# A change to a kernel

A Trainium2 kernel in raw Bass. Each change is traced through the code before it is run; then its result is given, and at the end why.

## The inputs

From the reference program:

~~~python
kernel_name = 'mk_flamingo_gated_d1_seqx_r8_6bb5d5'
~~~

The reference program's inputs, by name, type and shape:

~~~text
x: float32 [64, 128, 128]
ctx_1024: float32 [64, 77, 128]
mask_1x1xSxS2_ik0: int32 [1, 1, 128, 77]
g_xattn: float32 [1]
g_ffn: float32 [1]
L0_xattn_Wq: float32 [8, 8]
L0_xattn_Wk: float32 [8, 8]
L0_xattn_Wv: float32 [8, 8]
L0_xattn_Wo: float32 [128, 128]
L0_xattn_bo: float32 [128]
L0_ffn_shared_w1: float32 [256, 128]
L0_ffn_shared_w2: float32 [128, 256]
L0_ffn_expert_w1: float32 [8, 256, 128]
L0_ffn_expert_w2: float32 [8, 128, 256]
L0_ffn_router_w: float32 [8, 128]
L0_ffn_ln_gamma: float32 [128]
L0_ffn_ln_beta: float32 [128]
~~~

## The kernel

This version passes the check below. Parts that the changes do not touch are left out, as marked.

~~~python
import numpy as np
import concourse.bass as bass
from concourse import mybir
from contextlib import ExitStack
FP32 = mybir.dt.float32
BF16 = mybir.dt.bfloat16
I32 = mybir.dt.int32
FP32R = mybir.dt.float32r
ALU = mybir.AluOpType
ACT = mybir.ActivationFunctionType
AX = mybir.AxisListType
P = 128
B, SQ, D = 64, 128, 128
SK = 77
H = 16
HD = D // H
GH = 4
G = H // GH
GR = P // G
GK = GH * SK
SP = SK + 1
CH = 3
CR = GH * SP // CH
PIECES = 6
QB = 4
NQ = B // QB
XC = 8
QUANT = 14
E, F = 8, 256
FB = F // P
NE = E + 1
EPS = 1e-5
TOKENS = B * SQ
REGION = TOKENS + P
ROW = D + 4
NT = -(-(TOKENS // P + E - 1) // 12) * 12
LG = 384
RK = LG + 4 * 8
TOT = RK + 4 * 8
PARTS = 3
MR = P - SK
PAYS = 4
SLOTS = 6
NG = NT // 2 // SLOTS
MASKED = -1e20
BANK = 512
def ge(eng, sem, value):
    if not isinstance(value, int) or value > 0:
        eng.wait_ge(sem, value)
def build(nc, A):
    ctx = ExitStack()
    with ctx:
        def sb(name, shape, dt=FP32):
            return ctx.enter_context(nc.sbuf_tensor(name, shape, dt))
        def sem(name):
            return ctx.enter_context(nc.semaphore(name))
        PS = ctx.enter_context(nc.psum_tensor("PS", [P, 8, BANK], FP32))
        X = sb("X", [P, B, ROW])
        ctxq = sb("ctxq", [CR, 2, QB, CH, D])
        own = sb("own", [CR, CH, GR])
        ident = sb("ident", [P, P])
        identb = sb("identb", [P, P], BF16)
        ones = sb("ones", [P, P])
# ... lines 64 to 79 left out
        MT = sb("MT", [P, P])
        WVO = sb("WVO", [P, D])
# ... lines 82 to 84 left out
        tgf = sb("tgf", [P, 1])
        bo = sb("bo", [P, D])
        gamma = sb("gamma", [P, 1])
        beta = sb("beta", [P, 1])
        w1n = sb("w1n", [P, NE, FB, D])
        w2n = sb("w2n", [P, NE, F])
        wabs = sb("wabs", [P, NE, FB])
        half = sb("half", [P, NE, FB])
        nhalf = sb("nhalf", [P, NE, FB])
        wabs2 = sb("wabs2", [P, NE])
        half2 = sb("half2", [P, NE])
        nhalf2 = sb("nhalf2", [P, NE])
        rw = sb("rw", [E, D])
        carrier = sb("carrier", [P, 1])
        RWT = sb("RWT", [P, E])
        st = sb("st", [P, B, 6])
        mv = sb("mv", [P, B, 2])
        ve = sb("ve", [P, B])
        sd = sb("sd", [P, B])
        rstd = sb("rstd", [P, B])
        nmr = sb("nmr", [P, B])
        xn = sb("xn", [P, QB, D])
        hx = sb("hx", [P, QB, D])
        bo_part = sb("bo_part", [P, 3, D], BF16)
        bo_rest = sb("bo_rest", [P, D])
        bo3 = sb("bo3", [P, D], BF16)
        xT = sb("xT", [P, 2, QB * P])
        ctxp = sb("ctxp", [SK, QB, D])
        ctxT = sb("ctxT", [P, QB * SK])
        kp = sb("kp", [P, QB, SK])
        kbd = sb("kbd", [P, 2, QB, GH, SP])
        vm = sb("vm", [CR, 2, CH, G, GR])
        nm = sb("nm", [P, 2, H])
        nm_rest = sb("nm_rest", [P, H])
        nm3 = sb("nm3", [P, PARTS * H], BF16)
        shared = sb("shared", [P, 2 * G * CH * P])
        PT = shared[0:CR, :].rearrange("p (s g c) -> p s g c", s=2, g=G)
        rinv = sb("rinv", [P, P])
        oT = sb("oT", [P, P])
        lg = sb("lg", [P, B, E])
        lmax = sb("lmax", [P, B])
        eq = sb("eq", [P, QB, E])
        rank = sb("rank", [P, E])
        best = sb("best", [P, B])
        gate = sb("gate", [P, QB, E])
        zeroq = sb("zeroq", [P, QB])
        place = sb("place", [P, QB, E])
# ... lines 132 to 141 left out
        trib = sb("trib", [P, P], BF16)
        onesb = sb("onesb", [P, P], BF16)
        eqb = sb("eqb", [P, B, E], BF16)
        region0 = sb("region0", [P, NE])
# ... lines 146 to 161 left out
        xh = sb("xh", [P, 2, 2, D])
        hT = sb("hT", [P, 2, 2 * P])
        h1s = shared[:, 0:4 * F].rearrange("p (s f c) -> p s f c", s=2, f=FB)
        h1r = shared[:, 4 * F:8 * F].rearrange("p (s a f c) -> p s a f c", s=2, a=2, f=FB)
        res = sb("res", [P, SLOTS, 2, D])
        W2T = sb("W2T", [P, NE, FB, P])
        neg = sb("neg", [P, F])
        W1T = sb("W1T", [P, NE, FB, P], BF16)
        tin = sb("tin", [P, SLOTS, 2, ROW])
        rest = sb("rest", [P, 2 * P])
        hpart = sb("hpart", [P, 2, 3, 2 * P], BF16)
        x_in = [sem(f"x_in{c}") for c in range(XC)]
        qk_in, w_in, ffw_in = sem("qk_in"), sem("w_in"), sem("ffw_in")
        masks_early, qk_ready, MT_psum, MT_copied = (sem(x) for x in ("masks_early", "qk_ready", "MT_psum", "MT_copied"))
        pairs_ready, lists_ready = sem("pairs_ready"), sem("lists_ready")
        ctx_in = [sem("ctx_in0"), sem("ctx_in1")]
        ctx_zeroed = sem("ctx_zeroed")
        pool_c, dve_c = sem("pool_step"), sem("dve_step")
        consts_ready, var_ready, sd_ready, stats_ready = (sem(x) for x in ("consts_ready", "var_ready", "sd_ready", "stats_ready"))
        tanh_ready, bd_ready, wo_psum, wo_copied = (sem(x) for x in ("tanh_ready", "bd_ready", "wo_psum", "wo_copied"))
        wvo_psum, quantised, wT_psum, wT_copied = (sem(x) for x in ("wvo_psum", "quantised", "wT_psum", "wT_copied"))
        bo_ready, top_ready, gexp_ready = (sem(x) for x in ("bo_ready", "top_ready", "gexp_ready"))
        xn_ready, vm_ready = sem("xn_ready"), sem("vm_ready")
        xT_psum, xT_copied = sem("xT_psum"), sem("xT_copied")
        ctxT_psum, ctxT_copied, ctxp_in = sem("ctxT_psum"), sem("ctxT_copied"), sem("ctxp_in")
        kp_psum, kp_copied, kbd_ready = sem("kp_psum"), sem("kp_copied"), sem("kbd_ready")
        maskpad_ready = sem("maskpad_ready")
        maskT_psum, maskT_copied = sem("maskT_psum"), sem("maskT_copied")
        scores_ready, max_ready = sem("scores_ready"), sem("max_ready")
        split_step, nm_split = sem("split_step"), sem("nm_split")
        nmT_psum, moving_ready = sem("nmT_psum"), sem("moving_ready")
        shifted, exp_done = sem("shifted"), sem("exp_done")
        pv_done, o_ready, proj_done, x1_done = sem("pv_done"), sem("o_ready"), sem("proj_done"), sem("x1_done")
        x1_stats, rinv_done = sem("x1_stats"), sem("rinv_done")
        h_ready, hT_psum, hT_copied, logits_done = sem("h_ready"), sem("hT_psum"), sem("hT_copied"), sem("logits_done")
        aggregated, logits_kept = sem("aggregated"), sem("logits_kept")
        root_step = sem("root_step")
        eq_ready, ranks_psum, pos_ready, tables_ready = (sem(x) for x in ("eq_ready", "ranks_psum", "pos_ready", "tables_ready"))
        rw_psum, rw_copied = sem("rw_psum"), sem("rw_copied")
        thresholds_ready, w2_scaled = sem("thresholds_ready"), sem("w2_scaled")
        sorted_out = [sem(f"sorted_out{k}") for k in range(PAYS)]
        pads_out, carried = sem("pads_out"), sem("carried")
        tile_in = [sem(f"tile_in{k}") for k in range(SLOTS)]
        xh_ready, tileT_psum, tileT_copied, h_part, split_done = (sem(x) for x in ("xh_ready", "tileT_psum", "tileT_copied", "h_part", "split_done"))
        zs_psum, zr_psum, silu_done, y_psum, y_sum, res_ready = (sem(x) for x in ("zs_psum", "zr_psum", "silu_done", "y_psum", "y_sum", "res_ready"))
        out_done = [sem(f"out_done{k}") for k in range(SLOTS)]
        block = ctx.enter_context(nc.Block())
        N_W = 8
        FIRST = B // XC
        @block.sync
        def _(sp):
            def load_x(c):
                n = B // XC
                sp.dma_start(X[:, c * n:(c + 1) * n, 0:D],
                             A["x"][c * n:(c + 1) * n].rearrange("b q d -> q b d")).then_inc(x_in[c], 16)
            def load_ctx(q, s):
                ge(sp, vm_ready, QB * (q - 1))
                for i in range(GH):
                    row, end = i * SP, i * SP + SK
                    while row < end:
                        c = row // CR
                        stop = min(end, (c + 1) * CR)
                        k = row - i * SP
                        sp.dma_start(ctxq[row - c * CR:stop - c * CR, s, :, c, :],
                                     A["ctx"][bass.ds(q * QB, QB), k:k + stop - row].rearrange("b k d -> k b d")).then_inc(ctx_in[s], 16)
                        row = stop
            def load_ctxp(q):
                ge(sp, ctxT_psum, q)
                sp.dma_start(ctxp[:], A["ctx"][q * QB:(q + 1) * QB].rearrange("b k d -> k b d")).then_inc(ctxp_in, 16)
# ... lines 231 to 256 left out
            sp.wait_ge(pads_out, 16 * NE)
            def group(g, first=False):
                for k in range(SLOTS):
                    if not first:
                        sp.wait_ge(out_done[k], 32 * g)
                    for a in range(2):
                        row = sp.value_load(tile_row[0:1, bass.ds((g * SLOTS + k) * 2 + a, 1)], min_val=0, max_val=E * REGION)
                        sp.dma_start(tin[:, k, a, :], A["rows"][bass.ds(row, P), :]).then_inc(tile_in[k], 16)
            group(0, True)
            with sp.Fori(0, NG - 1) as gi:
                group(gi + 1)
# ... lines 268 to 270 left out
        def _(pool):
            n = [0]
            def step(ins):
                n[0] += 1
                ins.then_inc(pool_c, 1)
                pool.wait_ge(pool_c, n[0])
            def band(t, pattern, base_lo, base_hi, cm):
                step(nc.gpsimd.affine_select(out=t, in_=t, compare_op=ALU.is_ge, fill=0.0, base=base_lo,
                                             pattern=pattern, channel_multiplier=cm))
                step(nc.gpsimd.affine_select(out=t, in_=t, compare_op=ALU.is_ge, fill=0.0, base=base_hi,
                                             pattern=[[-s, c] for s, c in pattern], channel_multiplier=-cm))
            step(nc.gpsimd.memset(ident[:], 0.0))
            step(nc.gpsimd.affine_select(out=ident[:], in_=ident[:], compare_op=ALU.not_equal, fill=1.0,
                                         base=0, pattern=[[-1, P]], channel_multiplier=1))
            step(nc.gpsimd.memset(headsel[:], 1.0))
            band(headsel[:], [[-HD, H], [0, HD]], 0, HD - 1, 1)
            step(nc.gpsimd.memset(onesb[:], 1.0))
            step(nc.gpsimd.tensor_copy(identb[:], ident[:]))
            step(nc.gpsimd.memset(maskpad[:], 0.0))
            pool.sem_inc(masks_early, 1)
            step(nc.gpsimd.memset(ctxq[:], 0.0))
            pool.sem_inc(ctx_zeroed, 1)
            step(nc.gpsimd.memset(kbd[:], 0.0))
            step(nc.gpsimd.tensor_tensor(rowsel[:], headsel[:, 0:GH, 0], headsel[:, GH:2 * GH, 0], ALU.add))
            for g in (2, 3):
                step(nc.gpsimd.tensor_tensor(rowsel[:], rowsel[:], headsel[:, g * GH:(g + 1) * GH, 0], ALU.add))
            step(nc.gpsimd.memset(vm[:], 0.0))
            step(nc.gpsimd.memset(own[:], 1.0))
# ... lines 299 to 302 left out
            def expand_keys(b):
                q, j = b // QB, b % QB
                pool.wait_ge(kp_copied, q + 1)
                ge(pool, shifted, 2 * (b - 2 * QB) + 2)
                nc.gpsimd.tensor_tensor(kbd[:, q % 2, j, :, 0:SK], kp[:, j].unsqueeze(1).broadcast_to([P, GH, SK]),
                                        rowsel[:].unsqueeze(2).broadcast_to([P, GH, SK]), ALU.mult).then_inc(kbd_ready, 1)
# ... lines 309 to 314 left out
            for part_ in range(PARTS):
                step(nc.gpsimd.affine_select(out=pairs, in_=pairs, compare_op=ALU.not_equal, fill=1.0,
                                             base=-part_ * H, pattern=[[-1, H], [0, SK]], channel_multiplier=1))
            pool.sem_inc(pairs_ready, 1)
            def build_lists():
                step(nc.gpsimd.affine_select(out=trib[:], in_=onesb[:], compare_op=ALU.is_ge, fill=0.0, base=-1,
                                             pattern=[[1, P]], channel_multiplier=-1))
                for i in range(E):
                    step(nc.gpsimd.memset(rank[:, i:i + 1], float(E - i)))
                for i in range(NE):
                    step(nc.gpsimd.memset(region0[:, i:i + 1], float(i * REGION)))
                step(nc.gpsimd.iota(num_i[:], pattern=[[1, NT]], base=0, channel_multiplier=0))
                step(nc.gpsimd.tensor_copy(num[:], num_i[:]))
                step(nc.gpsimd.iota(tok_i[:], pattern=[[SQ, B]], base=0, channel_multiplier=1))
                step(nc.gpsimd.tensor_copy(X[:, :, D + 3:ROW].bitcast(I32), tok_i[:].unsqueeze(2)))
                step(nc.gpsimd.memset(padding[:], 0.0))
                step(nc.gpsimd.memset(padding[:, ROW - 1:ROW].bitcast(I32), TOKENS))
                pool.sem_inc(lists_ready, 1)
            def two_heads(t, chunk, group_):
                return bass.AP(t.tensor, t.offset, [list(t.ap[0]), [chunk + HD, CH], [group_, G], [1, 2 * HD]])
            def make_vm(b):
                q, j = b // QB, b % QB
                if j == 0:
                    pool.wait_ge(ctx_in[q % 2], 16 * PIECES * (q // 2 + 1))
                ge(pool, pv_done, b - 1)
                nc.gpsimd.tensor_tensor(two_heads(vm[:, b % 2], P, GR), two_heads(ctxq[:, q % 2, j], D, GR),
                                        two_heads(own[:], GR, 0), ALU.mult).then_inc(vm_ready, 1)
            def split_max(b):
                pool.wait_ge(max_ready, 2 * b + 2)
                ge(pool, nmT_psum, b)
                nc.gpsimd.tensor_copy(nm3[:, 0:H], nm[:, b % 2]).then_inc(split_step, 1)
                pool.wait_ge(split_step, 3 * b + 1)
                nc.gpsimd.tensor_tensor(nm_rest[:], nm[:, b % 2], nm3[:, 0:H], ALU.subtract).then_inc(split_step, 1)
                pool.wait_ge(split_step, 3 * b + 2)
                nc.gpsimd.tensor_copy(nm3[:, H:2 * H], nm_rest[:]).then_inc(split_step, 1)
                pool.wait_ge(split_step, 3 * b + 3)
                nc.gpsimd.tensor_tensor(nm3[:, 2 * H:3 * H], nm_rest[:], nm3[:, H:2 * H], ALU.subtract).then_inc(nm_split, 1)
            def root(q, part_):
                of = slice(q * QB, (q + 1) * QB)
                if part_ == 0:
                    pool.wait_ge(aggregated, QB * (q + 1))
                for k, (to, in0, in1, op) in enumerate((
                        (veq[:], mv[:, of, 1], var_scale[:], ALU.mult), (veq[:], veq[:], var_add[:], ALU.add),
                        (invq[:], veq[:], mhalf[:], ALU.pow), (sdq[:], invq[:], invq[:], ALU.mult),
                        (sdq[:], sdq[:], veq[:], ALU.mult), (sdq[:], sdq[:], mhalf[:], ALU.mult),
                        (sdq[:], sdq[:], threehalf[:], ALU.add), (X[:, of, D], invq[:], sdq[:], ALU.mult),
                        (X[:, of, D + 1], mv[:, of, 0], X[:, of, D], ALU.mult), (X[:, of, D + 1], X[:, of, D + 1], minus[:], ALU.mult))):
                    if (k >= 4) == part_:
                        nc.gpsimd.tensor_tensor(to, in0, in1, op).then_inc(root_step, 1)
                        pool.wait_ge(root_step, 10 * q + k + 1)
            def row_of(idx):
                return bass.IndirectOffsetOnAxis(ap=idx.bitcast(mybir.dt.uint32), axis=0)
            def store_rows(b):
                pool.wait_ge(pos_ready, b // QB + 1)
                nc.gpsimd.indirect_dma_start(out=A["rows"][:, :], out_offset=row_of(pos_i[:, b:b + 1]),
                                             in_=X[:, b, :], in_offset=None).then_inc(sorted_out[b % PAYS], 16)
            for b in range(B + 3):
                q, j = b // QB, b % QB
                if j == 0 and q >= 2:
                    root(q - 2, 1)
                if 1 <= b < B + 1:
                    make_vm(b - 1)
                if b >= 1 and b + QB - 1 < B:
                    expand_keys(b + QB - 1)
                if j == 3 and q >= 1:
                    root(q - 1, 0)
                if q >= 4:
                    store_rows(b - 4 * QB)
                if b < B:
                    split_max(b)
                if b == 0:
                    build_lists()
            root(NQ - 1, 0)
            root(NQ - 1, 1)
            for b in range(B - 4 * QB + 3, B):
                store_rows(b)
            def carry(n):
                pool.wait_ge(carried, n + 1)
                nc.gpsimd.tensor_tensor(carrier[:], rank[:, 0:1], rank[:, 0:1], ALU.add).then_inc(carried, 1)
            nc.gpsimd.memset(carrier[:], 0.0).then_inc(carried, 1)
            def group(g):
                for k in range(SLOTS):
                    pool.wait_ge(res_ready, g * SLOTS + k + 1)
                    carry(g * SLOTS + k)
                    for a in range(2):
                        nc.gpsimd.indirect_dma_start(out=A["out"].rearrange("b q d -> (b q) d"),
                                                     out_offset=row_of(tin[:, k, a, ROW - 1:ROW]),
                                                     in_=res[:, k, a, :], in_offset=None,
                                                     bounds_check=TOKENS - 1, oob_is_err=False).then_inc(out_done[k], 16)
            with pool.Fori(0, NG) as gi:
                group(gi)
        @block.vector
        def _(dve):
            n = [0]
            def step(ins, signal=None):
                if signal is not None:
                    ins.then_inc(signal, 1)
                    dve.wait_ge(signal, 1)
                    return
                n[0] += 1
                ins.then_inc(dve_c, 1)
                dve.wait_ge(dve_c, n[0])
            def gather_stats(lo, hi):
                for b in range(lo, hi):
                    if b % (B // XC) == 0:
                        dve.wait_ge(x_in[b // (B // XC)], 16)
                    ins = nc.vector.bn_stats(st[:, b, :], X[:, b, 0:D])
                step(ins)
                for b in range(lo, hi):
                    ins = nc.vector.bn_aggr(mv[:, b, :], st[:, b, :])
                step(ins)
            def add_eps(of, nth):
                nc.vector.tensor_scalar(ve[:, of], mv[:, of, 1], EPS, None, ALU.add).then_inc(var_ready, 1)
                dve.wait_ge(var_ready, nth)
            def scales(of, nth):
                dve.wait_ge(sd_ready, nth)
                step(nc.vector.reciprocal(rstd[:, of], sd[:, of]))
                step(nc.vector.tensor_tensor(sd[:, of], rstd[:, of], rstd[:, of], ALU.mult))
                step(nc.vector.tensor_tensor(sd[:, of], sd[:, of], ve[:, of], ALU.mult))
                step(nc.vector.tensor_scalar(sd[:, of], sd[:, of], -0.5, 1.5, ALU.mult, ALU.add))
                step(nc.vector.tensor_tensor(rstd[:, of], rstd[:, of], sd[:, of], ALU.mult))
                step(nc.vector.tensor_scalar(rstd[:, of], rstd[:, of], seen[:], None, ALU.mult))
                nc.vector.scalar_tensor_tensor(nmr[:, of], mv[:, of, 0], -1.0, rstd[:, of], ALU.mult, ALU.mult).then_inc(stats_ready, 1)
                dve.wait_ge(stats_ready, nth)
# ... lines 439 to 442 left out
            step(ins, qk_ready)
            step(nc.vector.tensor_scalar(maskneg[:], mask_i[:].unsqueeze(1).broadcast_to([P, GH, SK]), 0.0, MASKED,
                                         ALU.is_equal, ALU.mult))
            step(nc.vector.tensor_scalar(maskpad[:, MR:P], mask_i[:], 0.0, MASKED, ALU.is_equal, ALU.mult), maskpad_ready)
            step(nc.vector.tensor_reduce(seen[:], maskneg[:, 0], AX.X, ALU.max))
            step(nc.vector.tensor_scalar(seen[:], seen[:], 0.0, None, ALU.is_equal))
            gather_stats(0, FIRST)
            add_eps(slice(0, FIRST), 1)
            dve.wait_ge(MT_psum, 1)
            step(nc.vector.tensor_copy(MT[:], PS[:, 1, 0:P]), MT_copied)
            scales(slice(0, FIRST), 1)
            dve.wait_ge(w_in, 16 * N_W)
            step(nc.vector.tensor_tensor(wv_bd[:], wv8[:].unsqueeze(1).broadcast_to([P, H, HD]), headsel[:], ALU.mult))
            dve.wait_ge(tanh_ready, 1)
            step(nc.vector.tensor_scalar(bo[:], bo[:], tgx[:], None, ALU.mult), bd_ready)
            dve.wait_ge(wo_psum, 1)
            step(nc.vector.tensor_copy(woT[:], PS[:, 0, 0:P]), wo_copied)
            dve.wait_ge(wvo_psum, 1)
            step(nc.vector.tensor_scalar(WVO[:], PS[:, 0, 0:D], tgx[:], None, ALU.mult))
            dve.wait_ge(rw_psum, 1)
            step(nc.vector.tensor_copy(RWT[:], PS[:, 4, 0:E]), rw_copied)
            def split_bias():
                step(nc.vector.tensor_copy(bo_part[:, 0], bo[:]))
                step(nc.vector.tensor_tensor(bo_rest[:], bo[:], bo_part[:, 0], ALU.subtract))
                step(nc.vector.tensor_copy(bo_part[:, 1], bo_rest[:]))
                step(nc.vector.tensor_tensor(bo_rest[:], bo_rest[:], bo_part[:, 1], ALU.subtract))
                step(nc.vector.tensor_copy(bo_part[:, 2], bo_rest[:]))
                step(nc.vector.tensor_scalar(bo3[:], bo_part[:, 0], ident[:, 0:1], None, ALU.mult))
                step(nc.vector.scalar_tensor_tensor(bo3[:], bo_part[:, 1], ident[:, 1:2], bo3[:], ALU.mult, ALU.add))
                step(nc.vector.scalar_tensor_tensor(bo3[:], bo_part[:, 2], ident[:, 2:3], bo3[:], ALU.mult, ALU.add), bo_ready)
            split_bias()
            def take_max(b, u):
                dve.wait_ge(scores_ready, 2 * b + u + 1)
                ge(dve, nm_split, b - 1)
                nc.vector.tensor_reduce(nm[:, b % 2, 2 * u * GH:2 * (u + 1) * GH].rearrange("p (g i) -> p g i", g=2),
                                        PS[:, 0:2, 0:GK].rearrange("p g (i k) -> p g i k", k=SK),
                                        AX.X, ALU.max, negate=True).then_inc(max_ready, 1)
            def normalise(b):
                dve.wait_ge(pv_done, b + 1)
                nc.vector.reciprocal(rinv[:], PS[:, 7, P:2 * P]).then_inc(rinv_done, 1)
                dve.wait_ge(rinv_done, b + 1)
                ge(dve, proj_done, b)
                nc.vector.tensor_tensor(oT[:], PS[:, 7, 0:P], rinv[:], ALU.mult).then_inc(o_ready, 1)
            def residual(b):
                dve.wait_ge(proj_done, b + 1)
                xb = X[:, b, 0:D]
                nc.vector.tensor_tensor(xb, xb, PS[:, 7, 2 * P:3 * P], ALU.add).then_inc(x1_done, 1)
                dve.wait_ge(x1_done, b + 1)
                nc.vector.bn_stats(st[:, bass.ds(b, 1), :].squeeze(1), xb).then_inc(x1_stats, 1)
            def aggregate(b):
                dve.wait_ge(x1_stats, b + 1)
                nc.vector.bn_aggr(mv[:, b, :], st[:, b, :]).then_inc(aggregated, 1)
            def quad_of(q):
                return slice(q * QB, (q + 1) * QB)
            shape = [P, QB, E]
            def best_logit(q, bank):
                step(nc.vector.tensor_reduce(lmax[:, quad_of(q)], PS[:, bank, LG:RK].rearrange("p (b e) -> p b e", e=E), AX.X, ALU.max))
                nc.vector.tensor_tensor(lg[:, quad_of(q)], PS[:, bank, LG:RK].rearrange("p (b e) -> p b e", e=E),
                                        lmax[:, quad_of(q)].unsqueeze(2).broadcast_to(shape), ALU.subtract).then_inc(top_ready, 1)
                dve.wait_ge(top_ready, q + 1)
            def mark_equals(q):
                step(nc.vector.tensor_tensor(eq[:], lg[:, quad_of(q)], zeroq[:].unsqueeze(2).broadcast_to(shape), ALU.is_equal))
                step(nc.vector.tensor_tensor(eq[:], eq[:], rank[:].unsqueeze(1).broadcast_to(shape), ALU.mult))
            def choose(q):
                step(nc.vector.tensor_reduce(best[:, quad_of(q)], eq[:], AX.X, ALU.max))
                nc.vector.tensor_tensor(eqb[:, quad_of(q)], eq[:], best[:, quad_of(q)].unsqueeze(2).broadcast_to(shape),
                                        ALU.is_equal).then_inc(eq_ready, 1)
            def read_ranks(q, bank):
                dve.wait_ge(ranks_psum, q + 1)
                step(nc.vector.tensor_tensor(place[:], PS[:, bank, RK:TOT].rearrange("p (b e) -> p b e", e=E),
                                             free_row[:, q % 2].unsqueeze(1).broadcast_to(shape), ALU.add))
                step(nc.vector.tensor_tensor(free_row[:, (q + 1) % 2], PS[:, bank, TOT:TOT + E], free_row[:, q % 2], ALU.add))
            def take_place(q):
                step(nc.vector.tensor_tensor(place[:], place[:], eqb[:, quad_of(q)], ALU.mult))
                step(nc.vector.tensor_reduce(pos[:, quad_of(q)], place[:], AX.X, ALU.add))
            def finish_rows(q):
                step(nc.vector.tensor_tensor(pos_i[:, quad_of(q)], pos[:, quad_of(q)], zeroq[:], ALU.add))
                dve.wait_ge(gexp_ready, q + 1)
                step(nc.vector.tensor_reduce(topp[:, quad_of(q)], gate[:], AX.X, ALU.add))
                nc.vector.reciprocal(X[:, quad_of(q), D + 2], topp[:, quad_of(q)]).then_inc(pos_ready, 1)
                dve.wait_ge(pos_ready, q + 1)
            def sum_sizes(e):
                step(nc.vector.tensor_reduce(wabs[:, e], w1n[:, e], AX.X, ALU.add, apply_absolute_value=True))
                step(nc.vector.tensor_reduce(wabs2[:, e:e + 1], w2n[:, e], AX.X, ALU.add, apply_absolute_value=True))
            def thresholds():
                step(nc.vector.tensor_scalar(wabs[:], wabs[:], 1.0 / D, 1e-5, ALU.mult, ALU.max))
                step(nc.vector.tensor_scalar(wabs2[:], wabs2[:], 1.0 / F, 1e-5, ALU.mult, ALU.max))
                for s_, hh, nh in ((wabs, half, nhalf), (wabs2, half2, nhalf2)):
                    step(nc.vector.tensor_scalar(hh[:], s_[:], 0.5, None, ALU.mult))
                    step(nc.vector.tensor_scalar(nh[:], s_[:], -0.5, None, ALU.mult))
                step(nc.vector.tensor_scalar(wabs2[:], wabs2[:], tgf[:], None, ALU.mult), thresholds_ready)
            def mark_negative(w, nh, e):
                step(nc.vector.tensor_tensor(neg[:].rearrange("p (b d) -> p b d", b=w.shape[1]), w,
                                             nh.broadcast_to(list(w.shape)), ALU.is_lt))
            def ternary_w1(e):
                for f in range(FB):
                    ins = nc.vector.scalar_tensor_tensor(w1n[:, e, f], w1n[:, e, f], half[:, e, f:f + 1], neg[:, f * D:(f + 1) * D],
                                                         ALU.is_gt, ALU.subtract)
                step(ins)
            def ternary_w2(e):
                nc.vector.scalar_tensor_tensor(w2n[:, e], w2n[:, e], half2[:, e:e + 1], neg[:],
                                               ALU.is_gt, ALU.subtract).then_inc(quantised, 1)
                dve.wait_ge(quantised, e + 1)
            def keep_wT(e):
                dve.wait_ge(wT_psum, e + 1)
                nc.vector.tensor_copy(W1T[:, e], PS[:, 2 + 2 * (e % 2), 0:F])
                nc.vector.tensor_copy(W2T[:, e], PS[:, 3 + 2 * (e % 2), 0:F]).then_inc(wT_copied, 1)
# ... lines 550 to 599 left out
            for q, bank, copies in ((NQ - 2, 7, (3, 4)), (NQ - 1, 1, (7, 8))):
# ... lines 601 to 609 left out
                if q == NQ - 2:
                    for e in (5, 6):
                        keep_wT(e)
            step(nc.vector.tensor_tensor(counts[:], free_row[:, 0], region0[:, 0:E], ALU.subtract))
            step(nc.vector.tensor_scalar(tile_f[:], num[:], float(P), None, ALU.mult))
            step(nc.vector.tensor_tensor(cmp_k[:], counts[:].unsqueeze(2).broadcast_to([P, E, TOKENS // P]),
# ... lines 616 to 635 left out
            def normalise_tile(g, k):
                n = g * SLOTS + k
                dve.wait_ge(tile_in[k], 32 * (g + 1))
                ge(dve, tileT_psum, n - 1)
                for a in range(2):
                    ins = nc.vector.tensor_scalar(xh[:, k % 2, a], tin[:, k, a, 0:D], tin[:, k, a, D:D + 1],
                                                  tin[:, k, a, D + 1:D + 2], ALU.mult, ALU.add)
                ins.then_inc(xh_ready, 1)
# ... lines 644 to 656 left out
            def combine(g, k):
                n = g * SLOTS + k
                dve.wait_ge(y_psum, n + 1)
                y = PS[:, 4 + k % 2, :].rearrange("p (a w d) -> p a w d", a=2, w=2)
                nc.vector.tensor_tensor(res[:, k], tin[:, k, :, 0:D], y[:, :, 0], ALU.add).then_inc(y_sum, 1)
                dve.wait_ge(y_sum, n + 1)
                for a in range(2):
                    ins = nc.vector.scalar_tensor_tensor(res[:, k, a], y[:, a, 1], tin[:, k, a, D + 2:D + 3], res[:, k, a],
                                                         ALU.mult, ALU.add)
                ins.then_inc(res_ready, 1)
            normalise_tile(0, 0)
            normalise_tile(0, 1)
            split(0, 0)
            def group(g, first=False, last=False):
                for k in range(SLOTS):
                    if k < SLOTS - 2:
# ... lines 673 to 689 left out
        def _(act):
# ... lines 691 to 697 left out
            act.dma_start(gf[:], A["g_f"].unsqueeze(0).broadcast_to([P, 1])).then_inc(w_in, 16)
            act.dma_start(bo[:], A["bo"].unsqueeze(0).broadcast_to([P, D])).then_inc(w_in, 16)
            act.dma_start(gamma[:], A["gamma"].unsqueeze(1)).then_inc(w_in, 16)
            act.dma_start(beta[:], A["beta"].unsqueeze(1)).then_inc(w_in, 16)
            act.dma_start(rw[:], A["rw"][:, :]).then_inc(w_in, 16)
            def roots_of(of, nth):
                act.wait_ge(var_ready, nth)
                nc.scalar.activation(sd[:, of], ve[:, of], ACT.Sqrt).then_inc(sd_ready, 1)
            roots_of(slice(0, FIRST), 1)
            def normalised(to, b):
                return nc.scalar.activation(to[:, b % QB, :], X[:, b, 0:D], ACT.Identity, bias=nmr[:, b:b + 1], scale=rstd[:, b:b + 1])
            def make_xn(q, pair):
                if q == 2:
                    act.wait_ge(stats_ready, 2)
                if pair == 0:
                    ge(act, xT_psum, q)
                normalised(xn, QB * q + 2 * pair)
                ins = normalised(xn, QB * q + 2 * pair + 1)
                if pair == 1:
                    ins.then_inc(xn_ready, 1)
            def make_h(q, pair):
                if pair == 0:
                    act.wait_ge(root_step, 10 * q + 10)
                    ge(act, hT_psum, q)
                for b in (QB * q + 2 * pair, QB * q + 2 * pair + 1):
                    ins = nc.scalar.activation(hx[:, b % QB, :], X[:, b, 0:D], ACT.Identity, bias=X[:, b, D + 1:D + 2], scale=X[:, b, D:D + 1])
                if pair == 1:
                    ins.then_inc(h_ready, 1)
            def copy_h(q):
                act.wait_ge(hT_psum, q + 1)
                nc.scalar.activation(hq[:], PS[:, 6, :], ACT.Identity,
                                     bias=beta[:], scale=gamma[:]).then_inc(hT_copied, 1)
            def copy_xT(q):
                act.wait_ge(xT_psum, q + 1)
                ge(act, shifted, 2 * QB * (q - 1))
                nc.scalar.copy(xT[:, q % 2], PS[:, 6, :]).then_inc(xT_copied, 1)
            def copy_ctxT(q):
                act.wait_ge(ctxT_psum, q + 1)
                nc.scalar.copy(ctxT[:], PS[:, 6, 0:QB * SK]).then_inc(ctxT_copied, 1)
            def copy_kp(q):
                act.wait_ge(kp_psum, q + 1)
                ge(act, kbd_ready, QB * q)
                nc.scalar.copy(kp[:].rearrange("p j k -> p (j k)"), PS[:, 6, 0:QB * SK]).then_inc(kp_copied, 1)
            def copy_max(b):
                act.wait_ge(nmT_psum, b + 1)
                ge(act, shifted, 2 * b)
                nc.scalar.copy(moving[0:PARTS * H, :], PS[0:PARTS * H, 2, 0:P]).then_inc(moving_ready, 1)
            def exps(b, u):
                act.wait_ge(shifted, 2 * b + 2 - u)
                ge(act, pv_done, b - 1)
                nc.scalar.activation(PT[:, b % 2, 2 * u:2 * u + 2, :], PS[0:CR, 2 + 2 * u:4 + 2 * u, 0:CH * P], ACT.Exp,
                                     scale=float(1.0 / np.sqrt(HD))).then_inc(exp_done, 1)
# ... lines 750 to 763 left out
            def exp_logits(q):
                act.wait_ge(top_ready, q + 1)
                ge(act, pos_ready, q)
                nc.scalar.activation(gate[:], lg[:, q * QB:(q + 1) * QB], ACT.Exp).then_inc(gexp_ready, 1)
            def scale_w2(e):
                act.wait_ge(quantised, e + 1)
                nc.scalar.activation(w2n[:, e], w2n[:, e], ACT.Identity, scale=wabs2[:, e:e + 1]).then_inc(w2_scaled, 1)
# ... lines 771 to 806 left out
            def copy_tileT(g, k):
                n = g * SLOTS + k
                act.wait_ge(tileT_psum, n + 1)
                ge(act, split_done, n - 1)
                nc.scalar.activation(hT[:, k % 2], PS[:, 6, 0:2 * P], ACT.Identity,
                                     bias=beta[:], scale=gamma[:]).then_inc(tileT_copied, 1)
# ... lines 813 to 828 left out
            copy_tileT(0, 0)
            def group(g, last=False):
                experts = nc.values_load_multi_w_load_instructions(
                    tile_e[0:1, bass.ds(2 * SLOTS * g, 2 * SLOTS)], engines=[mybir.EngineType.Activation], min_val=0, max_val=E - 1,
                    skip_runtime_bounds_check_because="tile_e is a count of 0 or more, kept to E - 1 by a minimum")[1]
                for k in range(SLOTS):
                    if k < SLOTS - 1:
                        copy_tileT(g, k + 1)
                    elif not last:
                        copy_tileT(g + 1, 0)
                    silus(g, k, experts[2 * k:2 * k + 2])
            group(0)
            with act.Fori(0, NG - 2) as gi:
                group(gi + 1)
            group(NG - 1, last=True)
        @block.tensor
        def _(pe):
            def keep_busy(n):
                for _ in range(n):
                    nc.tensor.matmul(PS[:, 3, :], onesb[:], onesb[:].unsqueeze(1).broadcast_to([P, BANK // P, P]),
                                     start=True, stop=True)
            pe.wait_ge(masks_early, 1)
            keep_busy(6)
            pe.wait_ge(qk_ready, 1)
            nc.tensor.matmul(PS[:, 1, 0:P], wk_bd[:].rearrange("p h d -> p (h d)"),
                             wq_bd[:].rearrange("p h d -> p (h d)"), start=True, stop=True).then_inc(MT_psum, 1)
            def transpose_x(q):
                pe.wait_ge(xn_ready, q + 1)
                for j in range(QB):
                    ins = nc.tensor.transpose(PS[:, 6, j * P:(j + 1) * P], xn[:, j, :], ident[:])
                ins.then_inc(xT_psum, 1)
            def transpose_ctx(q):
                pe.wait_ge(ctxp_in, 16 * (q + 1))
                for j in range(QB):
                    ins = nc.tensor.transpose(PS[:, 6, j * SK:(j + 1) * SK], ctxp[:, j, :], ident[0:SK, 0:SK])
                ins.then_inc(ctxT_psum, 1)
            def project_keys(q):
                pe.wait_ge(ctxT_copied, q + 1)
                nc.tensor.matmul(PS[:, 6, 0:QB * SK], MT[:], ctxT[:], start=True, stop=True).then_inc(kp_psum, 1)
            def put_mask(b, u):
                ge(pe, max_ready, 2 * b + u)
                for v in range(2):
                    nc.tensor.matmul(PS[:, v, 0:GK], identb[:], maskneg[:].rearrange("p i k -> p (i k)"),
                                     start=True, stop=False)
            def scores(b, u):
                q, j = b // QB, b % QB
                if u == 0:
                    if j == 0:
                        pe.wait_ge(xT_copied, q + 1)
                    pe.wait_ge(kbd_ready, b + 1)
                for v in range(2):
                    g = 2 * u + v
                    r = slice(g * GR, (g + 1) * GR)
                    ins = nc.tensor.matmul(PS[:, v, 0:GK].rearrange("p (i k) -> p i k", k=SK), xT[r, q % 2, j * P:(j + 1) * P],
                                           kbd[r, q % 2, j, :, 0:SK], start=False, stop=True, tile_position=(g * GR, 0))
                ins.then_inc(scores_ready, 1)
            def transpose_max(b):
                pe.wait_ge(nm_split, b + 1)
                ge(pe, exp_done, 2 * b)
                nc.tensor.matmul(PS[0:PARTS * H, 2, 0:P], nm3[:], identb[:], start=True, stop=True).then_inc(nmT_psum, 1)
            def scores_of_pairs(b, u):
                q, j = b // QB, b % QB
                ge(pe, exp_done, 2 * b - u)
                for c in range(CH):
                    for g in (2 * u, 2 * u + 1):
                        r = slice(g * GR, (g + 1) * GR)
                        nc.tensor.matmul(PS[0:CR, 2 + g, c * P:(c + 1) * P],
                                         kbd[r, q % 2, j].rearrange("p i k -> p (i k)")[:, c * CR:(c + 1) * CR],
                                         xT[r, q % 2, j * P:(j + 1) * P], start=c == 0, stop=False,
                                         tile_position=(g * GR, 0), skip_group_check=True)
            def shift(b, u):
                pe.wait_ge(moving_ready, b + 1)
                if b == 0:
                    pe.wait_ge(pairs_ready, 1)
                    pe.wait_ge(maskT_copied, 1)
                for g in (2 * u, 2 * u + 1):
                    for c in range(CH):
                        ins = nc.tensor.matmul(PS[0:CR, 2 + g, c * P:(c + 1) * P],
                                               pairsel[:, g].rearrange("p i k -> p (i k)")[:, c * CR:(c + 1) * CR],
                                               moving[:], start=False, stop=c == CH - 1, skip_group_check=True)
                ins.then_inc(shifted, 1)
            def weigh(b):
# ... lines 911 to 918 left out
                            ins = nc.tensor.matmul(PS[g * GR:(g + 1) * GR, 7, col:col + P], w[:, c, :] if col else w[:, c, g, :],
                                                   PT[:, b % 2, g, c * P:(c + 1) * P], start=c == 0, stop=c == CH - 1,
                                                   tile_position=(0, g * GR))
                ins.then_inc(pv_done, 1)
            def rank_rows(q, bank):
                pe.wait_ge(eq_ready, q + 1)
                of = [eqb[:, q * QB + i] for i in range(QB)]
                for i in range(QB - 1):
                    n = QB - 1 - i
                    nc.tensor.matmul(PS[:, bank, RK + (i + 1) * E:TOT].rearrange("p (b e) -> p b e", e=E), onesb[:],
                                     of[i].unsqueeze(1).broadcast_to([P, n, E]), start=i == 0, stop=False,
                                     skip_group_check=True)
                nc.tensor.matmul(PS[:, bank, RK:TOT], trib[:], eqb[:, q * QB:(q + 1) * QB].rearrange("p b e -> p (b e)"),
                                 start=False, stop=True, skip_group_check=True)
                for i in range(QB):
                    ins = nc.tensor.matmul(PS[:, bank, TOT:TOT + E], onesb[:], of[i], start=i == 0, stop=i == QB - 1,
                                           skip_group_check=True)
                return ins
            def project(b, logits_of=None, ranks_of=None):
                pe.wait_ge(o_ready, b + 1)
                ge(pe, x1_done, b)
                if b == 0:
                    pe.wait_ge(bo_ready, 1)
                nc.tensor.matmul(PS[:, 7, 2 * P:2 * P + D], oT[:], WVO[:], start=True, stop=False)
                ins = nc.tensor.matmul(PS[:, 7, 2 * P:2 * P + D], onesb[:], bo3[:], start=False, stop=True)
                if logits_of is not None:
                    ins = logits()
                if ranks_of is not None:
                    rank_rows(ranks_of, 7).then_inc(ranks_psum, 1)
                ins.then_inc(proj_done, 1)
            def transpose_h(q):
                pe.wait_ge(h_ready, q + 1)
                for j in range(QB):
                    ins = nc.tensor.transpose(PS[:, 6, j * P:(j + 1) * P], hx[:, j, :], ident[:])
                ins.then_inc(hT_psum, 1)
            def logits(bank=7):
                for j in range(QB):
                    ins = nc.tensor.matmul(PS[:, bank, LG + j * E:LG + (j + 1) * E],
                                           hq[:, j * P:(j + 1) * P], RWT[:], start=True, stop=True)
                return ins
            def misc_free(b):
                q, j = b // QB, b % QB
                if j == 0 and q + 1 < NQ:
                    pe.wait_ge(kp_copied, q + 2)
                if j == 1 and q + 1 < NQ:
                    pe.wait_ge(xT_copied, q + 2)
                if j == 2 and q + 2 < NQ:
                    pe.wait_ge(ctxT_copied, q + 3)
                if j == 3 and q >= 2:
                    pe.wait_ge(hT_copied, q - 1)
            def misc(b):
                q, j = b // QB, b % QB
                if b > 0:
                    misc_free(b - 1)
                if j == 0 and q + 1 < NQ:
                    project_keys(q + 1)
                if j == 1 and q + 1 < NQ:
                    transpose_x(q + 1)
                if j == 2 and q + 2 < NQ:
                    transpose_ctx(q + 2)
                if j == 3 and q >= 2:
                    transpose_h(q - 2)
            pe.wait_ge(maskpad_ready, 1)
            nc.tensor.matmul(PS[:, 5, 0:P], maskpad[:], identb[:], start=True, stop=True).then_inc(maskT_psum, 1)
            transpose_ctx(0)
            pe.wait_ge(MT_copied, 1)
# ... lines 985 to 988 left out
            keep_busy(4)
            pe.wait_ge(bd_ready, 1)
            nc.tensor.transpose(PS[:, 0, 0:P], wo_sb[:], ident[:]).then_inc(wo_psum, 1)
            pe.wait_ge(wo_copied, 1)
            nc.tensor.matmul(PS[:, 0, 0:P], wv_bd[:].rearrange("p h d -> p (h d)"), woT[:],
                             start=True, stop=True).then_inc(wvo_psum, 1)
            nc.tensor.transpose(PS[:, 4, 0:E], rw[:], ident[0:E, 0:E]).then_inc(rw_psum, 1)
            pe.wait_ge(rw_copied, 1)
            pe.wait_ge(xT_copied, 1)
# ... lines 998 to 1000 left out
            for t in range(B + 3):
# ... lines 1002 to 1007 left out
                if t >= 3:
                    q, j = t // QB - 3, t % QB
                    project(t - 3, q if q >= 0 and j == 0 else None, q if q >= 0 and j == 2 else None)
                if t < B:
                    misc(t)
# ... lines 1013 to 1023 left out
            def transpose_weights(e):
                if e == 0:
                    pe.wait_ge(exp_done, 2 * B)
                    pe.wait_ge(w2_scaled, NE)
                if e >= 2:
                    pe.wait_ge(wT_copied, e - 1)
                for f in range(FB):
                    nc.tensor.transpose(PS[:, 2 + 2 * (e % 2), f * P:(f + 1) * P], w1n[:, e, f, :], ident[:])
                for f in range(FB):
                    ins = nc.tensor.transpose(PS[:, 3 + 2 * (e % 2), f * P:(f + 1) * P],
                                              w2n[:, e, f * P:(f + 1) * P], ident[:])
                ins.then_inc(wT_psum, 1)
            misc_free(B - 1)
# ... lines 1037 to 1040 left out
            pe.wait_ge(x1_done, B)
            pe.wait_ge(top_ready, NQ - 2)
            logits(7).then_inc(logits_done, 1)
            for e in (3, 4):
# ... lines 1045 to 1054 left out
            def load_experts(first_tile, n):
                return nc.values_load_multi_w_load_instructions(
                    tile_e[0:1, bass.ds(first_tile, n)], engines=[mybir.EngineType.PE], min_val=0, max_val=E - 1,
                    skip_runtime_bounds_check_because="tile_e is a count of 0 or more, kept to E - 1 by a minimum")[1]
            def transpose_tile(g, k):
                n = g * SLOTS + k
                pe.wait_ge(xh_ready, n + 1)
                ge(pe, tileT_copied, n)
                for a in range(2):
                    ins = nc.tensor.transpose(PS[:, 6, a * P:(a + 1) * P], xh[:, k % 2, a], ident[:])
                ins.then_inc(tileT_psum, 1)
            def first_layer(g, k, experts):
# ... lines 1067 to 1099 left out
            transpose_tile(0, 0)
            def group(g, first=False, last=False):
                experts = load_experts(0, 2 * SLOTS) if first else load_experts(2 * SLOTS * g - 4, 2 * SLOTS + 4)
                if not first:
# ... lines 1104 to 1119 left out
NAMES = {"x": "x", "ctx": "ctx_1024", "mask": "mask_1x1xSxS2_ik0", "g_x": "g_xattn", "g_f": "g_ffn",
# ... lines 1121 to 1123 left out
def kernel(**inputs):
# ... lines 1125 to 1128 left out
    for short, name in NAMES.items():
        a = np.ascontiguousarray(inputs[name])
        arrays[f"in_{short}"] = a
        args[short] = nc.dram_tensor(f"in_{short}", a.shape, mybir.dt.from_np(a.dtype), kind="ExternalInput").ap()
    args["out"] = nc.dram_tensor("out", (B, SQ, D), FP32, kind="ExternalOutput").ap()
    args["rows"] = nc.dram_tensor("rows", (E * REGION + P, ROW), FP32, kind="Internal").ap()
# ... lines 1135 to 1138 left out
~~~

## The check

Each version is built for the chip and then run in the instruction-level simulator with its race detector on. The run must end, and the outputs must be finite and agree with the reference within bounds. A version can fail by a data race, a semaphore race, a deadlock, NaN or inf, wrong values, a read of memory that it has not written, or a refusal by the build. The simulator fills memory that was never written with NaN and refuses most reads of bytes that still belong to an earlier tile.

## Change 1, to the kernel above

~~~diff
--- before.py
+++ after.py
@@ -105,9 +105,6 @@
         nmr = sb("nmr", [P, B])
         xn = sb("xn", [P, QB, D])
         hx = sb("hx", [P, QB, D])
-        bo_part = sb("bo_part", [P, 3, D], BF16)
-        bo_rest = sb("bo_rest", [P, D])
-        bo3 = sb("bo3", [P, D], BF16)
         xT = sb("xT", [P, 2, QB * P])
         ctxp = sb("ctxp", [SK, QB, D])
         ctxT = sb("ctxT", [P, QB * SK])
@@ -180,7 +177,7 @@
         consts_ready, var_ready, sd_ready, stats_ready = (sem(x) for x in ("consts_ready", "var_ready", "sd_ready", "stats_ready"))
         tanh_ready, bd_ready, wo_psum, wo_copied = (sem(x) for x in ("tanh_ready", "bd_ready", "wo_psum", "wo_copied"))
         wvo_psum, quantised, wT_psum, wT_copied = (sem(x) for x in ("wvo_psum", "quantised", "wT_psum", "wT_copied"))
-        bo_ready, top_ready, gexp_ready = (sem(x) for x in ("bo_ready", "top_ready", "gexp_ready"))
+        top_ready, gexp_ready = sem("top_ready"), sem("gexp_ready")
         xn_ready, vm_ready = sem("xn_ready"), sem("vm_ready")
         xT_psum, xT_copied = sem("xT_psum"), sem("xT_copied")
         ctxT_psum, ctxT_copied, ctxp_in = sem("ctxT_psum"), sem("ctxT_copied"), sem("ctxp_in")
@@ -192,6 +189,7 @@
         nmT_psum, moving_ready = sem("nmT_psum"), sem("moving_ready")
         shifted, exp_done = sem("shifted"), sem("exp_done")
         pv_done, o_ready, proj_done, x1_done = sem("pv_done"), sem("o_ready"), sem("proj_done"), sem("x1_done")
+        bias_added = sem("bias_added")
         x1_stats, rinv_done = sem("x1_stats"), sem("rinv_done")
         h_ready, hT_psum, hT_copied, logits_done = sem("h_ready"), sem("hT_psum"), sem("hT_copied"), sem("logits_done")
         aggregated, logits_kept = sem("aggregated"), sem("logits_kept")
@@ -339,6 +337,11 @@
                 ge(pool, pv_done, b - 1)
                 nc.gpsimd.tensor_tensor(two_heads(vm[:, b % 2], P, GR), two_heads(ctxq[:, q % 2, j], D, GR),
                                         two_heads(own[:], GR, 0), ALU.mult).then_inc(vm_ready, 1)
+            def add_bias(b):
+                if b == 0:
+                    pool.wait_ge(bd_ready, 1)
+                pool.wait_ge(xn_ready, b // QB + 1)
+                nc.gpsimd.tensor_tensor(X[:, b, 0:D], X[:, b, 0:D], bo[:], ALU.add).then_inc(bias_added, 1)
             def split_max(b):
                 pool.wait_ge(max_ready, 2 * b + 2)
                 ge(pool, nmT_psum, b)
@@ -381,7 +384,8 @@
                 if q >= 4:
                     store_rows(b - 4 * QB)
                 if b < B:
-                    split_max(b)
+                    add_bias(b)
+                split_max(b)
                 if b == 0:
                     build_lists()
             root(NQ - 1, 0)
@@ -461,16 +465,6 @@
             step(nc.vector.tensor_scalar(WVO[:], PS[:, 0, 0:D], tgx[:], None, ALU.mult))
             dve.wait_ge(rw_psum, 1)
             step(nc.vector.tensor_copy(RWT[:], PS[:, 4, 0:E]), rw_copied)
-            def split_bias():
-                step(nc.vector.tensor_copy(bo_part[:, 0], bo[:]))
-                step(nc.vector.tensor_tensor(bo_rest[:], bo[:], bo_part[:, 0], ALU.subtract))
-                step(nc.vector.tensor_copy(bo_part[:, 1], bo_rest[:]))
-                step(nc.vector.tensor_tensor(bo_rest[:], bo_rest[:], bo_part[:, 1], ALU.subtract))
-                step(nc.vector.tensor_copy(bo_part[:, 2], bo_rest[:]))
-                step(nc.vector.tensor_scalar(bo3[:], bo_part[:, 0], ident[:, 0:1], None, ALU.mult))
-                step(nc.vector.scalar_tensor_tensor(bo3[:], bo_part[:, 1], ident[:, 1:2], bo3[:], ALU.mult, ALU.add))
-                step(nc.vector.scalar_tensor_tensor(bo3[:], bo_part[:, 2], ident[:, 2:3], bo3[:], ALU.mult, ALU.add), bo_ready)
-            split_bias()
             def take_max(b, u):
                 dve.wait_ge(scores_ready, 2 * b + u + 1)
                 ge(dve, nm_split, b - 1)
@@ -485,6 +479,7 @@
                 nc.vector.tensor_tensor(oT[:], PS[:, 7, 0:P], rinv[:], ALU.mult).then_inc(o_ready, 1)
             def residual(b):
                 dve.wait_ge(proj_done, b + 1)
+                dve.wait_ge(bias_added, b + 1)
                 xb = X[:, b, 0:D]
                 nc.vector.tensor_tensor(xb, xb, PS[:, 7, 2 * P:3 * P], ALU.add).then_inc(x1_done, 1)
                 dve.wait_ge(x1_done, b + 1)
@@ -937,10 +932,7 @@
             def project(b, logits_of=None, ranks_of=None):
                 pe.wait_ge(o_ready, b + 1)
                 ge(pe, x1_done, b)
-                if b == 0:
-                    pe.wait_ge(bo_ready, 1)
-                nc.tensor.matmul(PS[:, 7, 2 * P:2 * P + D], oT[:], WVO[:], start=True, stop=False)
-                ins = nc.tensor.matmul(PS[:, 7, 2 * P:2 * P + D], onesb[:], bo3[:], start=False, stop=True)
+                ins = nc.tensor.matmul(PS[:, 7, 2 * P:2 * P + D], oT[:], WVO[:], start=True, stop=True)
                 if logits_of is not None:
                     ins = logits()
                 if ranks_of is not None:
~~~

### Trace

1. Hunks in order.
   - SBUF tensors `bo_part`, `bo_rest`, `bo3` go.
   - Semaphore `bo_ready` goes; `top_ready` and `gexp_ready` are made on a line of their own.
   - Semaphore `bias_added` is added.
   - On Pool, `add_bias(b)` is defined: it waits on `bd_ready` and `xn_ready`, reads `X[:, b, 0:D]` and `bo`, writes `X[:, b, 0:D]`, and increments `bias_added`.
   - In the Pool loop, `add_bias(b)` stands under `if b < B:`, and `split_max(b)` moves one level out.
   - On DVE, `split_bias` and its call go.
   - `residual` gains a wait on `bias_added`.
   - `project` loses the `bo_ready` wait and the `onesb`/`bo3` matmul; the `oT`/`WVO` matmul gets `stop=True` and carries `ins`.

2. Removed names. `bo_part`, `bo_rest` and `bo3` were used by `split_bias` and by the second matmul of `project`, and both are gone. `bo_ready` was signalled in the last step of `split_bias` and awaited in `project(0)`, also gone. The two remaining names on the rewritten line keep their uses: `top_ready` in `best_logit` and `gexp_ready` in `exp_logits`. SBUF use shrinks.

3. What else did the `bo_ready` wait carry? It ordered the DVE write of `WVO` ahead of PE's read in `project(0)`. That write is `step(nc.vector.tensor_scalar(WVO[:], ...))`, and `step` makes DVE wait for `dve_c` before going on. `project` still begins with `pe.wait_ge(o_ready, b + 1)`, and `o_ready` is raised in `normalise`, which DVE issues after that completed step. PE also waits on `rw_copied`, raised by a still later DVE step. The order of `WVO` survives the removal.

4. Is `add_bias` legal on Pool? Its operands `X` and `bo` are SBUF fp32 of shape [128, 128]. The Trainium skill's PSUM page says GpSimd cannot touch PSUM, and no PSUM operand appears here. The shapes agree, and in-place use with identical patterns is elementwise.

5. Who wrote `bo` before Pool reads it? ACT's DMA loads it under `w_in`; DVE waits `16 * N_W` and then scales it in `step(..., bd_ready)`. Pool waits `bd_ready` ≥ 1 at b = 0, and later Pool instructions follow that wait on the same queue. The count of `bd_ready` is 1, so the wait can be met.

6. Can `add_bias(b)` spoil an X that ACT or DVE still needs unbiased?
   - ACT reads X in `normalised` for quad q; the second call of pair 1 raises `xn_ready`, the last of the quad's four. At b = 0 Pool waits for 1, at b = 5 for 2, at b = 63 for 16. ScalarE is strict FIFO by the Trainium skill's tensor-engine page, so the earlier three reads are ahead of the increment.
   - DVE's `bn_stats` of blocks 0 to 7 completes through `step` in `gather_stats(0, FIRST)` before `scales`, which feeds `nmr` and `rstd` to ACT. For the rest, `make_xn` at q = 2 waits `stats_ready` ≥ 2, so `xn_ready` ≥ 3 comes after those statistics too, as far as the printed calls show.
   - The load DMAs precede these statistics through `x_in`.
   Reads of the original x are therefore ordered ahead of the addition.

7. Later users of X: `residual(b)` waits `bias_added` ≥ b + 1 and `proj_done` ≥ b + 1, then adds PSUM. The increments come from Pool alone, one per b, so `bias_added` reaches 64 and b = 63 waits for 64. `make_h` reads X after `root_step`, which follows `aggregated`, which follows `residual`. `store_rows` reads X after `pos_ready`, later again. The `tok_i` copy writes column D + 3, disjoint from 0:D. The sum x + bias + projection is the same in value as before.

8. Does `add_bias(b)` placed ahead of `split_max(b)` make a cycle in the early trips? At b = 0 it needs `xn_ready` ≥ 1, which ACT raises before the scores of block 0 exist; `split_max(0)` already needed those scores through `max_ready` ≥ 2. At b = 32 it needs `xn_ready` ≥ 9; `xT` of quad 8 comes from that same `xn`, and the scores of block 32 need it. The new wait asks for nothing later than the old one did. For `bd_ready`, DVE's step comes before `take_max` of block 0. No cycle arises from these waits.

9. The Pool loop: `for b in range(B + 3)` runs b from 0 to 66. Before the change, `split_max(b)` stood under `if b < B:`, so its last trip was b = 63. Now the guard covers only `add_bias(b)`; `split_max(b)` is at the loop's own level and runs at b = 64, 65 and 66. Its first line is `pool.wait_ge(max_ready, 2 * b + 2)`.
   - b = 0: wait for 2.
   - b = 31: wait for 64.
   - b = 63: wait for 128.
   - b = 64: wait for 130.

10. How far does `max_ready` climb? Its increments are in `take_max(b, u)`, one each, u in 0 and 1. A block index of 64 or above would need `scores_ready` past 128, from `scores(b, u)`, which waits `kbd_ready` ≥ b + 1. `expand_keys` runs under `b + QB - 1 < B`, plus the calls for the first blocks, so `kbd_ready` ends at 64 and `scores(64, 0)` would want 65. The total of `max_ready` is thus 2 · 64 = 128. The call sites of `take_max` are among the omitted lines, but the change leaves them alone, and `kbd_ready` caps them. The wait for 130 is never met.

11. What is stuck behind it? At b = 64 Pool has done `root(14, 1)`, `make_vm(63)` and `store_rows(48)`, then stops at `split_max(64)`. Still unissued are `store_rows(49)` onward, `root(15, 0)` and `root(15, 1)`. `make_h(15, 0)` on ACT waits `root_step` ≥ 160, which never comes, and the remaining `sorted_out` increments are missing. The scatter loop writing `out` is never reached. Nothing on another engine can raise `max_ready`.

12. Remaining place: `project` now has one matmul with `start=True, stop=True` into bank 7, columns 256:384; the later `logits` and `rank_rows` write other columns, and `residual` reads after `proj_done`, carried by this `ins` or the later one. Nothing is lost there.

13. Weighing: the data and ordering of the bias addition hold in steps 3 to 8. The fault of steps 9 to 11 is certain on every schedule, since 130 exceeds the final 128. The forecast is a hang, with Pool waiting for ever on `max_ready` at b = 64.

Verdict before the run: it deadlocks (chance of passing: 2 in 100).

### Result

The version deadlocked.

~~~text
DeadlockException: Deadlock detected!
simulate(): machine quiescent with 52 timeline(s) still parked — deadlock:
  core 0 I-12084: parked on SemWait { wait: SyncWait { sync_type: semaphore, id: 164, ant_name: Some("h_ready"), wait_mode: sem_ge_imm, wait_value: Some(16), wait_reg: None }, receive_overhead_ns: 29 }
  core 0 I-209: parked on SemWait { wait: SyncWait { sync_type: semaphore, id: 174, ant_name: Some("tables_ready"), wait_mode: sem_ge_imm, wait_value: Some(1), wait_reg: None }, receive_overhead_ns: 0 }
  core 0 I-2452: parked on SemWait { wait: SyncWait { sync_type: semaphore, id: 150, ant_name: Some("max_ready"), wait_mode: s
~~~

## Trying a fix

Steps 9 to 11 found this fault: the third parked line names `max_ready`, cut before its value, which step 9 puts at 130 against a final 128. The parked `h_ready` wait for 16 and `tables_ready` wait for 1 follow from Pool's stall. `split_max(b)` has to stand under `if b < B:` again.

~~~diff
--- before.py
+++ after.py
@@ -386,5 +386,5 @@
                 if b < B:
                     add_bias(b)
-                split_max(b)
+                    split_max(b)
                 if b == 0:
                     build_lists()
~~~

With the guard over both calls, Pool's last wait on `max_ready` is for 128, which `take_max` supplies, and trips 64 to 66 go on to `store_rows` and `root`. The bias addition stays on Pool. The first hang may have hidden a race on `X` or a rounding difference in the expert choice; the printed waits order the reads before the addition, so a pass is likely. Chance of passing: 85 in 100.

The patched version passed the check.

The pass confirms that the misplaced `split_max(b)` caused the hang, and the check found no other fault; the patched version was not run on a chip. The try rested partly on left-out lines: the calls of `make_xn`, the later statistics of `X`, and the lines that raise and await `tables_ready`. The patch cures the fault and adds no wait. It gives up nothing of the change: `add_bias(b)` still runs on Pool, and the `bo3` matmul stays out of `project`. The forecast's two doubts, a race on `X` and a different expert choice, did not show in this run.

## Why change 1 failed

The deciding rule comes from the code: a wait for more than all increments together can supply never ends. Before the change, the guard `if b < B:` kept `split_max` out of the trips in which the loop only drains its later stages. A chip would be harmed too, since the Trainium skill's page on debugging hangs lists unsatisfiable semaphore waits as a cause.

The trace in hindsight. The forecast before the first run was right. Steps 9 and 10 decided it and hold: one runs the loop past its last block, the other sets the wait against the whole supply. Step 11's count for `root_step` recounts as 10 · 15 + 10. The last sentence of step 7 is true only in exact arithmetic: the kernel formed x + (projection + bias) and now forms (x + bias) + projection, which can round differently in fp32. That has no part in the hang.

Step 10 rested partly on left-out lines: the calls of `take_max` and the first four calls of `expand_keys`; the printed loop supplies blocks 4 to 63. The patched version keeps the whole bias move, and its pass agrees with the orderings found in steps 3 to 8 and 12; that settles nothing about a chip.

To carry over. When an edit inserts a call under a guard in a loop that runs past the last block, check which calls the guard still covers, and compare each wait in the extra trips with the total number of increments.
